# Ordering of the residual, bias and layer-norm steps on the Vector engine in the final node-update pipeline of the GNN layer kernel

A Trainium2 kernel in raw Bass, reviewed for correctness before it was run.

## The reference

~~~python
import numpy as np
import jax
import jax.numpy as jnp
def _softmax(x, axis=-1):
    return jax.nn.softmax(x, axis=axis)
def _gelu(x):
    return jax.nn.gelu(x, approximate=True)
def _silu(x):
    return jax.nn.silu(x)
def _sigmoid(x):
    return jax.nn.sigmoid(x)
def _layernorm(x, axis=-1, eps=1e-05):
    m = jnp.mean(x, axis=axis, keepdims=True)
    v = jnp.var(x, axis=axis, keepdims=True)
    return (x - m) / jnp.sqrt(v + eps)
def _scatter_add(tgt, idx, src, axis=0):
    return tgt.at[idx].add(src)
def _segment_sum(src, seg, n):
    return jax.ops.segment_sum(src, seg, n)
kernel_name = 'mk_gnn_resnorm_d1_gnn_r8_42d599'
def setup_inputs(seed: int=0):
    np.random.seed(seed)
    _w = jnp.asarray
    def _rec_inputs():
        import jax
        import jax.numpy as jnp
        _gk = jax.random.key(seed)
        x = -0.000202 + 1 * jax.random.normal(jax.random.fold_in(_gk, 1), (6250, 128), jnp.float32)
        src = jax.random.randint(jax.random.fold_in(_gk, 2), (100000,), 0, 6250, jnp.int32)
        dst = jnp.minimum((6250 * jax.random.uniform(jax.random.fold_in(_gk, 3), (100000,)) ** 2.0).astype(jnp.int32), 49999)
        _o = jnp.argsort(dst, stable=True)
        src = src[_o]
        dst = dst[_o]
        return (x, src, dst)
    x, src, dst = _rec_inputs()
    def _L0_gnn_setup():
        import jax, jax.numpy as jnp
        import numpy as np
        N_NODES = 6250
        N_EDGES = 100000
        NODE_DIM = 128
        HIDDEN = 256
        def _glorot(key, shape):
            fan_in, fan_out = (shape[0], shape[1])
            lim = np.sqrt(6.0 / (fan_in + fan_out)).astype(np.float32)
            return jax.random.uniform(key, shape, jnp.float32, -lim, lim)
        key = jax.random.key(seed)
        ks = jax.random.split(key, 12)
        node_features = jax.random.normal(ks[0], (N_NODES, NODE_DIM), jnp.float32)
        edge_index = jax.random.randint(ks[1], (2, N_EDGES), 0, N_NODES, jnp.int64)
        return {'node_features': node_features, 'edge_index': edge_index, 'Wm1': _glorot(ks[2], (2 * NODE_DIM, HIDDEN)), 'bm1': jnp.zeros((HIDDEN,), jnp.float32), 'Wm2': _glorot(ks[3], (HIDDEN, HIDDEN)), 'bm2': jnp.zeros((HIDDEN,), jnp.float32), 'Wm3': _glorot(ks[4], (HIDDEN, NODE_DIM)), 'bm3': jnp.zeros((NODE_DIM,), jnp.float32), 'Wn1': _glorot(ks[5], (2 * NODE_DIM, HIDDEN)), 'bn1': jnp.zeros((HIDDEN,), jnp.float32), 'Wn2': _glorot(ks[6], (HIDDEN, NODE_DIM)), 'bn2': jnp.zeros((NODE_DIM,), jnp.float32)}
    _L0_gnn_all = _L0_gnn_setup()
    _L0_gnn_in = {k: v for k, v in _L0_gnn_all.items() if k in ('Wm1', 'bm1', 'Wm2', 'bm2', 'Wm3', 'bm3', 'Wn1', 'bn1', 'Wn2', 'bn2')}
    del _L0_gnn_all
    return {'x': x, 'src': src, 'dst': dst, 'L0_gnn_Wm1': _L0_gnn_in['Wm1'], 'L0_gnn_bm1': _L0_gnn_in['bm1'], 'L0_gnn_Wm2': _L0_gnn_in['Wm2'], 'L0_gnn_bm2': _L0_gnn_in['bm2'], 'L0_gnn_Wm3': _L0_gnn_in['Wm3'], 'L0_gnn_bm3': _L0_gnn_in['bm3'], 'L0_gnn_Wn1': _L0_gnn_in['Wn1'], 'L0_gnn_bn1': _L0_gnn_in['bn1'], 'L0_gnn_Wn2': _L0_gnn_in['Wn2'], 'L0_gnn_bn2': _L0_gnn_in['bn2']}
def reference(x, src, dst, L0_gnn_Wm1, L0_gnn_bm1, L0_gnn_Wm2, L0_gnn_bm2, L0_gnn_Wm3, L0_gnn_bm3, L0_gnn_Wn1, L0_gnn_bn1, L0_gnn_Wn2, L0_gnn_bn2):
    import jax
    import jax.numpy as jnp
    def _L0_gnn_ref(node_features, edge_index, Wm1, bm1, Wm2, bm2, Wm3, bm3, Wn1, bn1, Wn2, bn2):
        import jax, jax.numpy as jnp
        import numpy as np
        N_NODES = 6250
        N_EDGES = 100000
        NODE_DIM = 128
        HIDDEN = 256
        def _glorot(key, shape):
            fan_in, fan_out = (shape[0], shape[1])
            lim = np.sqrt(6.0 / (fan_in + fan_out)).astype(np.float32)
            return jax.random.uniform(key, shape, jnp.float32, -lim, lim)
        num_nodes = node_features.shape[0]
        row, col = (edge_index[0], edge_index[1])
        msg_in = jnp.concatenate([node_features[row], node_features[col]], axis=-1)
        h = jax.nn.relu(msg_in @ Wm1 + bm1)
        h = jax.nn.relu(h @ Wm2 + bm2)
        messages = h @ Wm3 + bm3
        agg = jax.ops.segment_sum(messages, col, num_segments=num_nodes)
        count = jax.ops.segment_sum(jnp.ones((messages.shape[0],), messages.dtype), col, num_segments=num_nodes)
        agg = agg / jnp.clip(count, 1.0)[:, None]
        node_in = jnp.concatenate([node_features, agg], axis=-1)
        upd = jax.nn.relu(node_in @ Wn1 + bn1) @ Wn2 + bn2
        return node_features + upd
    edge_index = jnp.stack([src, dst])
    x = _layernorm(x + _L0_gnn_ref(x, edge_index, L0_gnn_Wm1, L0_gnn_bm1, L0_gnn_Wm2, L0_gnn_bm2, L0_gnn_Wm3, L0_gnn_bm3, L0_gnn_Wn1, L0_gnn_bn1, L0_gnn_Wn2, L0_gnn_bn2), axis=-1)
    return x
_drawn_inputs = setup_inputs
def setup_inputs(seed=0):
    import zlib
    import numpy as np
    out = dict(_drawn_inputs(seed))
    spreads = {'L0_gnn_bm1': (0.0, 0.79),
     'L0_gnn_bm2': (0.0, 0.382),
     'L0_gnn_bm3': (0.0, 0.382),
     'L0_gnn_bn1': (0.0, 0.1),
     'L0_gnn_bn2': (0.0, 0.1)}
    factors = {}
    for name, (base, spread) in spreads.items():
        noise = np.random.default_rng([zlib.crc32(name.encode()), seed]).standard_normal(out[name].shape)
        drawn = base * np.exp(spread * noise) if base else spread * noise
        out[name] = jnp.asarray(drawn.astype(out[name].dtype))
    for name, factor in factors.items():
        out[name] = (out[name] * factor).astype(out[name].dtype)
    return out
~~~

## The kernel before

This version failed with a data race:

~~~text
RaceCondition: Single-core race (core 0)
WRITE(b_tab) without proper synchronization with prior op READ(b_tab) which is DVE instruction #3177, but this WRITE is only synchronized with DVE instructions through #3176.
Prior Instruction I-2669 : DVE TensorScalarPtr wait:S[s_out_stored0]>=352 out=[dt.float32@b_tab_set+8876:[[25088, 128], [1, 128]]] in=[dt.float32@b_tab_set+8588:[[25088, 128], [1, 128]], dt.float32@b_tab_set+8850:[[25088, 128], [1, 1]], dt.float32@b_tab_set+8854:[[25088, 128], [1, 1]]] op0=AluOpType.subtract reverse0=False op1=AluOpType.mult reverse1=False apply_transpose=False is_tensor_scalar_addr=False is_scalar_tensor_tensor=False is_tensor_tensor_scan=False negate_second_output=False  update:S[s_normalised]++1
Current Instruction I-2671 : DVE TensorScalarPtr wait:S[s_update_product]>=47 out=[dt.float32@b_tab_set+8588:[[25088, 128], [1, 128]]] in=[dt.float32@b_tab_set+5888:[[25088, 128], [1, 128]], 2, dt.float32@bank6_set:[[512, 128], [1, 128]]] op0=AluOpType.mult reverse0=False op1=AluOpType.add reverse1=False apply_transpose=False is_tensor_scalar_addr=False is_scalar_tensor_tensor=True is_tensor_tensor_scan=False negate_second_output=False  update:S[s_residual_added]++1
~~~

~~~python
from contextlib import ExitStack
import concourse.bass as bass
from concourse import mybir
F32 = mybir.dt.float32
F32R = mybir.dt.float32r
I32 = mybir.dt.int32
I16 = mybir.dt.int16
ALU = mybir.AluOpType
ACT = mybir.ActivationFunctionType
AX = mybir.AxisListType
P = 128
TB = 2
EB = TB * P
U = 4
EPS = 1e-5
def gnn_layer(nc, x, src, dst, Wm1, bm1, Wm2, bm2, Wm3, bm3, Wn1, bn1, Wn2, bn2, out):
    N, D = x.shape
    (E,) = src.shape
    H = Wm1.shape[1]
    KH = H // P
    NW = -(-N // P)
    NLAST = N - (NW - 1) * P
    NB = -(-E // EB)
    NB = -(-NB // U) * U
    GR = 4
    BG = NB // GR
    NI = NB // U
    PAD_DST = NW * P - 1
    HC = H + 2
    assert D == P and H == 2 * P and BG <= P and NI >= 3 and NW >= 4 and NW * P > N
    a_table = nc.dram_tensor("a_table", [NW * P, H], F32, kind="Internal").ap()
    dst16_dram = nc.dram_tensor("dst16_dram", [NB, EB], I16, kind="Internal").ap()
    win_dram = nc.dram_tensor("win_dram", [NB, 2], I32, kind="Internal").ap()
    with ExitStack() as ctx:
        def sb(name, shape, dt):
            return ctx.enter_context(nc.sbuf_tensor(name, shape, dt))
        def sem(name):
            return ctx.enter_context(nc.semaphore(name))
        b_tab = sb("b_tab", [P, NW, 2, H], F32)
        agg = sb("agg", [P, NW * HC], F32)
        iota16 = sb("iota16", [P, NW * P], I16)
        node_id = sb("node_id", [P, NW], F32)
        src_idx = sb("src_idx", [P, NB * TB], I32)
        dst_col = sb("dst_col", [P, NB * TB], F32)
        win_row = sb("win_row", [1, 2 * (NB + 8)], I32)
        w2 = sb("w2", [P, 2, KH, H], F32R)
        b1_all = sb("b1_all", [P, H], F32)
        b2_rows = sb("b2_rows", [33, H], F32R)
        ones2 = sb("ones2", [33, P], F32R)
        ident = sb("ident", [P, P], F32)
        x_now = sb("x_now", [P, 2, D], F32)
        a_edge = sb("a_edge", [P, U * TB, H], F32)
        idx_now = sb("idx_now", [P, U * TB], I32)
        dst_all = sb("dst_all", [P, 2, 2 * EB], I16)
        onehot_t = sb("onehot_t", [P, EB], F32R)
        b_win = sb("b_win", [P, 2, H], F32R)
        onehot = sb("onehot", [P, TB, P], F32R)
        h1 = sb("h1", [P, 2, 2, KH * EB], F32R)
        h2_hi = sb("h2_hi", [P, 2, TB, HC], F32R)
        h2_lo = sb("h2_lo", [P, 2, TB, H], F32R)
        bank = [ctx.enter_context(nc.psum_tensor(f"bank{i}", [P, 512], F32)) for i in range(8)]
        wab = h1[:, 0, :, :]
        xh = h2_lo[:, 0, 0, :].rearrange("p (a n) -> p a n", a=2)
        xl = h2_lo[:, 0, 1, :].rearrange("p (a n) -> p a n", a=2)
        edges_in = a_edge[:, :, :].rearrange("p a h -> p (a h)").bitcast(I32)
        def carve(region, at, cols):
            return region[:, at:at + cols], at + cols
        x_in, at = carve(agg, 0, NW * P)
        x_in = x_in.rearrange("p (w d) -> p w d", w=NW)
        w_stage, at = carve(agg, at, 4 * H)
        edges_f, at = carve(agg, at, 2 * GR * EB)
        edges16, at = carve(agg, at, GR * EB // 2)
        edges16 = edges16.bitcast(I16)
        a_out, at = carve(agg, at, 2 * H)
        a_out = a_out.rearrange("p (a h) -> p a h", a=2)
        b_tmp, at = carve(agg, at, 2 * H)
        b_tmp = b_tmp.rearrange("p (a h) -> p a h", a=2)
        b2_in, at = carve(agg, at, H)
        b2_hi, at = carve(agg, at, H)
        minmax, at = carve(agg, at, 2 * GR)
        minmax_i, at = carve(agg, at, 2 * GR)
        minmax_i = minmax_i.bitcast(I32)
        win_i, at = carve(agg, at, 2 * GR)
        win_i = win_i.bitcast(I32)
        assert at <= NW * HC
        fin = b_tab[:, :, :, :].rearrange("p w a h -> p (w a h)")
        f_x, at = carve(fin, 0, NW * P)
        f_x = f_x.rearrange("p (w d) -> p w d", w=NW)
        def pair(at, cols):
            v, at = carve(fin, at, 2 * cols)
            return v.rearrange("p (a c) -> p a c", a=2), at
        f_mean, at = pair(at, HC)
        f_rec, at = pair(at, 4)
        f_feat, at = pair(at, 3 * P)
        f_row, at = pair(at, P)
        f_msg, at = pair(at, P)
        f_hid, at = pair(at, H)
        f_y, at = pair(at, D)
        f_bn, at = pair(at, 16)
        f_out, at = pair(at, D)
        w3, at = carve(fin, at, KH * D)
        wn1, at = carve(fin, at, 2 * H)
        wn2, at = carve(fin, at, KH * D)
        bn2_all, at = carve(fin, at, D)
        b3_row, at = carve(fin, at, D)
        bn1_col, at = carve(fin, at, KH)
        assert at <= NW * 2 * H
        w3, wn1, wn2 = (v.rearrange("p (k d) -> p k d", k=2) for v in (w3, wn1, wn2))
        s_w = sem("s_weights_loaded")
        s_x = sem("s_x_loaded")
        s_edges = sem("s_edges_loaded")
        s_pad = sem("s_padding_set")
        s_zeros = sem("s_ident_zeroed")
        s_const = sem("s_constants")
        s_hi = sem("s_weights_hi")
        s_split = sem("s_weights_split")
        s_ef = sem("s_edges_as_float")
        s_mm = sem("s_min_max")
        s_wi = sem("s_min_max_int")
        s_win = sem("s_windows_found")
        s_d16 = sem("s_dst16_made")
        s_scr = sem("s_scratch_stored")
        s_row = sem("s_win_row_loaded")
        s_et = sem("s_edges_transposed")
        s_ec = sem("s_edge_columns")
        s_xn = sem("s_x_in_slot")
        s_xt = sem("s_x_transposed")
        s_xh = sem("s_x_hi")
        s_xl = sem("s_x_lo")
        s_ab = sem("s_ab_product")
        s_ac = sem("s_a_copied")
        s_as = [sem(f"s_a_stored{k}") for k in range(2)]
        s_bt = sem("s_b_biased")
        s_bh = sem("s_b_hi")
        s_bl = sem("s_b_lo")
        s_zero = sem("s_agg_zeroed")
        s_idx = sem("s_idx_copied")
        s_g = [sem(f"s_gathered{t}") for t in range(U * TB)]
        s_da = [sem(f"s_dst_all{c}") for c in range(2)]
        s_ta = sem("s_a_transposed")
        s_ot = sem("s_onehot_t_made")
        s_bw = sem("s_b_win_copied")
        s_ex = sem("s_expanded")
        s_h1h = sem("s_h1_hi")
        s_h1l = sem("s_h1_lo")
        s_w2 = sem("s_h2_product")
        s_h2h = sem("s_h2_hi")
        s_h2l = sem("s_h2_lo")
        s_oh = sem("s_onehot_made")
        s_sg = sem("s_segments_summed")
        s_end = sem("s_sums_complete")
        s_fz = sem("s_final_x_zeroed")
        s_fx = sem("s_final_loaded")
        s_f1 = sem("s_count_clamped")
        s_f2 = sem("s_count_inverted")
        s_fm = sem("s_mean")
        s_fxn = sem("s_final_x_in_slot")
        s_fmt = sem("s_mean_transposed")
        s_fc = sem("s_features_copied")
        s_fr = sem("s_mask_row")
        s_fg = sem("s_message_product")
        s_fa = sem("s_message_copied")
        s_fh = sem("s_hidden_product")
        s_fhr = sem("s_hidden_relu")
        s_fu = sem("s_update_product")
        s_fy = sem("s_residual_added")
        s_fb = sem("s_update_biased")
        s_fn = sem("s_bn_stats")
        s_fv = sem("s_mean_variance")
        s_fe = sem("s_variance_eps")
        s_fs = sem("s_std")
        s_fq = sem("s_std_inverted")
        s_fo = sem("s_normalised")
        s_fst = [sem(f"s_out_stored{k}") for k in range(2)]
        def windows(e, step, lag):
            first = lag + 2
            count = (NW - first) // 2
            for w in range(first):
                step(w, w % 2, w // 2)
            with e.Fori(0, count) as i:
                for k in range(2):
                    step(i * 2 + (first + k), (first + k) % 2, i + (first + k) // 2)
            for w in range(first + 2 * count, NW + lag):
                step(w, w % 2, w // 2)
        def live(w, back=0):
            return not isinstance(w, int) or 0 <= w - back < NW
        def used(w, back=0):
            return not isinstance(w, int) or w - back >= 2
        def bodies(e, body):
            body(0)
            with e.Fori(1, NI - 1) as i:
                body(i)
            body(NI - 1)
        def there(i, k):
            return not isinstance(i, int) or 0 <= U * i + k < NB
        def load_windows(e, i):
            vals = nc.values_load_multi_w_load_instructions(
                win_row[0:1, bass.ds(i * (2 * U), 2 * (U + 4))], engines=[e.engine], min_val=0, max_val=NW - 1,
                skip_runtime_bounds_check_because="dst is a node's number")[1]
            return {k: (vals[2 * k + 4], vals[2 * k + 5]) for k in range(-2, U + 2)}
        def further(e, lo, hi, step):
            with e.If(lo < hi):
                with e.Fori(lo + 1, hi + 1) as w:
                    step(w)
        def steps(i):
            return range(U + 2) if isinstance(i, int) and i == NI - 1 else range(U)
        def b_row(w, a):
            return b_tab[:, bass.ds(w, 1), a, :].rearrange("p o h -> p (o h)")
        def row_of(v, w):
            return v[:, bass.ds(w, 1), :].rearrange("p o d -> p (o d)")
        full = E // EB
        assert (GR - 1) * BG <= full
        loads = []
        for n in range(2):
            for g in range(GR):
                rows = min(full - g * BG, BG)
                if rows:
                    loads.append((n, g, 0, rows, EB))
            if E % EB:
                loads.append((n, GR - 1, rows, 1, E % EB))
        block = ctx.enter_context(nc.Block())
        @block.sync
        def _(sp):
            sp.wait_ge(s_pad, 3)
            for n, g, row, rows, edges in loads:
                at, e0 = (n * GR + g) * EB, (g * BG + row) * EB
                sp.dma_start(edges_in[row:row + rows, at:at + edges],
                             (dst, src)[n][e0:e0 + rows * edges].rearrange("(b e) -> b e", e=edges)
                             ).then_inc(s_edges, 16)
            sp.dma_start(x_in[:, 0:NW - 1, :], x[0:(NW - 1) * P, :].rearrange("(w p) d -> p w d", p=P)
                         ).then_inc(s_x, 16)
            sp.dma_start(x_in[0:NLAST, NW - 1, :], x[(NW - 1) * P:N, :]).then_inc(s_x, 16)
            sp.wait_ge(s_win, 1)
            sp.wait_ge(s_d16, 1)
            for g in range(GR):
                sp.dma_start(win_dram[g * BG:(g + 1) * BG, :], win_i[0:BG, 2 * g:2 * g + 2]).then_inc(s_scr, 16)
                sp.dma_start(dst16_dram[g * BG:(g + 1) * BG, :],
                             edges16[0:BG, g * EB:(g + 1) * EB]).then_inc(s_scr, 16)
            sp.wait_ge(s_scr, 32 * GR)
            sp.dma_start(win_row[0:1, 4:4 + 2 * NB], win_dram.rearrange("(o b) c -> o (b c)", o=1)
                         ).then_inc(s_row, 16)
            def store_a(w, k, half):
                if live(w):
                    sp.wait_ge(s_ac, w + 1)
                    sp.dma_start(a_table[bass.ds(w * P, P), :], a_out[:, k, :]).then_inc(s_as[k], 16)
            windows(sp, store_a, 0)
            def body(i):
                for c in range(2):
                    if there(i, -1):
                        sp.wait_ge(s_h1l, i * U + (2 * c - 2))
                    sp.dma_start(dst_all[:, c, :].rearrange("p (b e) -> p b e", b=2),
                                 dst16_dram[bass.ds(i * U + 2 * c, 2), :].partition_broadcast(P)
                                 ).then_inc(s_da[c], 16)
            bodies(sp, body)
            sp.wait_ge(s_end, 1)
            sp.dma_start(f_x[:, 0:NW - 1, :], x[0:(NW - 1) * P, :].rearrange("(w p) d -> p w d", p=P)
                         ).then_inc(s_fx, 16)
            sp.dma_start(w3, Wm3.rearrange("(k p) d -> p k d", p=P)).then_inc(s_fx, 16)
            sp.dma_start(wn1, Wn1.rearrange("(k p) d -> p k d", p=P)).then_inc(s_fx, 16)
            sp.dma_start(wn2, Wn2.rearrange("(k p) d -> p k d", p=P)).then_inc(s_fx, 16)
            sp.dma_start(bn2_all, bn2.partition_broadcast(P)).then_inc(s_fx, 16)
            sp.dma_start(b3_row[0:1, :], bm3.rearrange("(o d) -> o d", o=1)).then_inc(s_fx, 16)
            for k in range(KH):
                sp.dma_start(bn1_col[:, k:k + 1], bn1[k * P:(k + 1) * P].rearrange("(p o) -> p o", o=1)
                             ).then_inc(s_fx, 16)
            sp.wait_ge(s_fz, 1)
            sp.dma_start(f_x[0:NLAST, NW - 1, :], x[(NW - 1) * P:N, :]).then_inc(s_fx, 16)
            def store_out(w, k, half):
                if live(w):
                    sp.wait_ge(s_fo, w + 1)
                    if isinstance(w, int) and w == NW - 1:
                        sp.dma_start(out[(NW - 1) * P:N, :], f_out[0:NLAST, k, :]).then_inc(s_fst[k], 16)
                    else:
                        sp.dma_start(out[bass.ds(w * P, P), :], f_out[:, k, :]).then_inc(s_fst[k], 16)
            windows(sp, store_out, 0)
            for k in range(2):
                sp.wait_ge(s_fst[k], 16 * ((NW + 1 - k) // 2))
        @block.gpsimd
        def _(pool):
            pool.memset(edges_in[:, (GR - 1) * EB:GR * EB], PAD_DST).then_inc(s_pad, 1)
            pool.memset(edges_in[:, (2 * GR - 1) * EB:2 * GR * EB], 0).then_inc(s_pad, 1)
            pool.memset(x_in[:, NW - 1, :], 0.0).then_inc(s_pad, 1)
            pool.memset(ident[:, :], 0.0).then_inc(s_zeros, 1)
            pool.wait_ge(s_zeros, 1)
            pool.affine_select(out=ident[:, :], in_=ident[:, :], compare_op=ALU.not_equal, fill=1.0,
                               base=0, pattern=[[-1, P]], channel_multiplier=1).then_inc(s_const, 1)
            pool.memset(ones2[:, :].bitcast(F32), 1.0).then_inc(s_const, 1)
            pool.memset(b2_rows[:, :].bitcast(F32), 0.0).then_inc(s_const, 1)
            pool.memset(h2_hi[:, :, :, H:HC].bitcast(F32), 1.0).then_inc(s_const, 1)
            pool.iota(node_id[:, :], pattern=[[P, NW]], base=0, channel_multiplier=1,
                      allow_small_or_imprecise_dtypes=True).then_inc(s_const, 1)
            pool.iota(iota16[:, :], pattern=[[1, NW * P]], base=0, channel_multiplier=0,
                      allow_small_or_imprecise_dtypes=True).then_inc(s_const, 1)
            pool.memset(win_row[0:1, 0:4], 0).then_inc(s_const, 1)
            pool.memset(win_row[0:1, 4 + 2 * NB:2 * (NB + 8)], 0).then_inc(s_const, 1)
            pool.wait_ge(s_x, 32)
            def tables(w, k, half):
                if live(w):
                    if used(w):
                        pool.wait_ge(s_xt, w - 1)
                    pool.tensor_copy(x_now[:, k, :], row_of(x_in, w)).then_inc(s_xn, 1)
                if live(w, 2):
                    pool.wait_ge(s_bh, w - 1)
                    pool.tensor_tensor(b_row(w - 2, 1), b_tmp[:, k, :], b_row(w - 2, 0), ALU.subtract
                                       ).then_inc(s_bl, 1)
            windows(pool, tables, 2)
            for k in range(2):
                pool.wait_ge(s_as[k], 16 * ((NW + 1 - k) // 2))
            pool.wait_ge(s_ec, 2 * GR)
            def body(i):
                for k in range(U):
                    if there(i, -1):
                        pool.wait_ge(s_ta, i * U + (k - U + 1))
                    own = idx_now[:, k * TB:(k + 1) * TB]
                    pool.tensor_copy(own, src_idx[:, bass.ds(i * (U * TB) + k * TB, TB)]).then_inc(s_idx, 1)
                    pool.wait_ge(s_idx, i * U + (k + 1))
                    for t in range(k * TB, (k + 1) * TB):
                        pool.indirect_dma_start(a_edge[:, t, :], None, a_table,
                                                bass.IndirectOffsetOnAxis(ap=idx_now[:, t:t + 1], axis=0)
                                                ).then_inc(s_g[t], 16)
            bodies(pool, body)
            pool.wait_ge(s_end, 1)
            pool.memset(f_x[:, NW - 1, :], 0.0).then_inc(s_fz, 1)
            pool.wait_ge(s_fx, 16 * 9)
            def final(w, k, half):
                if live(w):
                    if used(w):
                        pool.wait_ge(s_fmt, w - 1)
                    pool.tensor_copy(x_now[:, k, :], row_of(f_x, w)).then_inc(s_fxn, 1)
            windows(pool, final, 0)
        @block.scalar
        def _(act):
            act.dma_start(w_stage[:, 0:2 * H].rearrange("p (k h) -> p k h", k=2),
                          Wm1.rearrange("(k p) h -> p k h", p=P)).then_inc(s_w, 16)
            act.dma_start(w_stage[:, 2 * H:4 * H].rearrange("p (k h) -> p k h", k=2),
                          Wm2.rearrange("(k p) h -> p k h", p=P)).then_inc(s_w, 16)
            act.dma_start(b1_all[:, :], bm1.partition_broadcast(P)).then_inc(s_w, 16)
            act.dma_start(b2_in[0:33, :], bm2.partition_broadcast(33)).then_inc(s_w, 16)
            act.wait_ge(s_w, 64)
            act.wait_ge(s_const, 8)
            act.copy(wab[:, 0, :], w_stage[:, 0:2 * H]).then_inc(s_hi, 1)
            act.copy(w2[:, 0, :, :].rearrange("p k h -> p (k h)"), w_stage[:, 2 * H:4 * H]).then_inc(s_hi, 1)
            act.copy(b2_hi[0:33, :].bitcast(F32R), b2_in[0:33, :]).then_inc(s_hi, 1)
            act.copy(b2_rows[0:1, :], b2_in[0:1, :]).then_inc(s_hi, 1)
            def tables(w, k, half):
                if live(w):
                    act.wait_ge(s_xt, w + 1)
                    if used(w):
                        act.wait_ge(s_ab, w - 1)
                    act.copy(xh[:, k, :], bank[k][:, 0:P]).then_inc(s_xh, 1)
                if live(w, 1):
                    act.wait_ge(s_ab, w)
                    if used(w, 1):
                        act.wait_ge(s_as[1 - k], ((w - 1) // 2 if isinstance(w, int) else half - 1 + k) * 16)
                    act.copy(a_out[:, 1 - k, :], bank[3 - k][:, 0:H]).then_inc(s_ac, 1)
                    act.wait_ge(s_bt, w)
                    act.copy(b_row(w - 1, 0).bitcast(F32R), b_tmp[:, 1 - k, :]).then_inc(s_bh, 1)
            windows(act, tables, 1)
            act.wait_ge(s_bl, NW)
            act.wait_ge(s_row, 16)
            pairs = act.alloc_register("expanded_pairs_act")
            act.reg_mov(pairs, 0)
            def copy_b(w):
                act.copy(b_win[:, :, :].rearrange("p a h -> p (a h)"),
                         b_tab[:, bass.ds(w, 1), :, :].rearrange("p o a h -> p (o a h)")).then_inc(s_bw, 1)
                act.reg_add(pairs, pairs, 1)
            def copy_b_when_free(w):
                act.wait_ge(s_ex, pairs)
                copy_b(w)
            def body(i):
                win = load_windows(act, i)
                if isinstance(i, int) and i == 0:
                    copy_b(win[0][0])
                for k in steps(i):
                    if there(i, k):
                        further(act, *win[k], copy_b_when_free)
                        if there(i, k + 1):
                            copy_b_when_free(win[k + 1][0])
                        else:
                            act.wait_ge(s_ex, pairs)
                        act.activation(h1[:, k % 2, 0, :], bank[k % 2][:, :], ACT.Relu).then_inc(s_h1h, 1)
                    if there(i, k - 1):
                        act.wait_ge(s_w2, i * U + k)
                        act.activation(h2_hi[:, (k - 1) % 2, :, 0:H],
                                       bank[2 + (k - 1) % 2][:, :].rearrange("p (t h) -> p t h", t=TB),
                                       ACT.Relu).then_inc(s_h2h, 1)
            bodies(act, body)
            def final(w, k, half):
                if live(w, 1):
                    act.wait_ge(s_fg, w)
                    act.copy(f_msg[:, 1 - k, :], bank[3 - k][:, 0:P]).then_inc(s_fa, 1)
                if live(w, 2):
                    act.wait_ge(s_fh, w - 1)
                    if used(w, 2):
                        act.wait_ge(s_fu, w - 3)
                    for h in range(KH):
                        act.activation(f_hid[:, k, h * P:(h + 1) * P], bank[4 + k][:, h * P:(h + 1) * P],
                                       ACT.Relu, bias=bn1_col[:, h:h + 1]).then_inc(s_fhr, 1)
                if live(w):
                    act.wait_ge(s_fmt, w + 1)
                    if used(w):
                        act.wait_ge(s_fh, w - 1)
                    act.copy(f_feat[:, k, :], bank[k][:, 0:3 * P]).then_inc(s_fc, 1)
                if live(w, 3):
                    act.wait_ge(s_fe, w - 2)
                    act.activation(f_bn[:, 1 - k, 9:10], f_bn[:, 1 - k, 8:9], ACT.Sqrt).then_inc(s_fs, 1)
            act.wait_ge(s_fx, 16 * 9)
            windows(act, final, 3)
        @block.vector
        def _(dve):
            dve.wait_ge(s_const, 8)
            dve.wait_ge(s_hi, 4)
            dve.tensor_tensor(wab[:, 1, :], w_stage[:, 0:2 * H], wab[:, 0, :].bitcast(F32), ALU.subtract
                              ).then_inc(s_split, 1)
            dve.tensor_tensor(w2[:, 1, :, :].rearrange("p k h -> p (k h)"), w_stage[:, 2 * H:4 * H],
                              w2[:, 0, :, :].rearrange("p k h -> p (k h)").bitcast(F32), ALU.subtract
                              ).then_inc(s_split, 1)
            dve.tensor_tensor(b2_rows[32:33, :], b2_in[32:33, :], b2_hi[32:33, :], ALU.subtract
                              ).then_inc(s_split, 1)
            dve.wait_ge(s_edges, 16 * len(loads))
            dve.tensor_copy(edges_f[0:BG, :], edges_in[0:BG, :]).then_inc(s_ef, 1)
            dve.tensor_copy(edges16[0:BG, :], edges_in[0:BG, 0:GR * EB]).then_inc(s_d16, 1)
            dve.wait_ge(s_ef, 1)
            dst_f = edges_f[0:BG, 0:GR * EB].rearrange("b (g e) -> b g e", g=GR)
            for n, op in enumerate((ALU.min, ALU.max)):
                dve.tensor_reduce(minmax[0:BG, n:2 * GR:2], dst_f, AX.X, op).then_inc(s_mm, 1)
            dve.wait_ge(s_mm, 2)
            dve.tensor_copy(minmax_i[0:BG, :], minmax[0:BG, :]).then_inc(s_wi, 1)
            dve.wait_ge(s_wi, 1)
            dve.tensor_single_scalar(win_i[0:BG, :], minmax_i[0:BG, :], 7, ALU.arith_shift_right
                                     ).then_inc(s_win, 1)
            for n, col in enumerate((dst_col, src_idx)):
                for g in range(GR):
                    dve.wait_ge(s_et, n * GR + g + 1)
                    dve.tensor_copy(col[:, g * BG * TB:(g + 1) * BG * TB].rearrange("p (b t) -> p t b", t=TB),
                                    bank[n * GR + g][:, 0:TB * BG].rearrange("p (t b) -> p t b", t=TB)
                                    ).then_inc(s_ec, 1)
            def tables(w, k, half):
                if live(w):
                    dve.wait_ge(s_xh, w + 1)
                    dve.tensor_tensor(xl[:, k, :], bank[k][:, 0:P], xh[:, k, :].bitcast(F32), ALU.subtract
                                      ).then_inc(s_xl, 1)
                if live(w, 1):
                    dve.wait_ge(s_ac, w)
                    if used(w, 1):
                        dve.wait_ge(s_bl, w - 2)
                    dve.tensor_tensor(b_tmp[:, 1 - k, :], bank[3 - k][:, H:2 * H], b1_all[:, :], ALU.add
                                      ).then_inc(s_bt, 1)
            windows(dve, tables, 1)
            dve.wait_ge(s_bl, NW)
            for k in range(2):
                dve.wait_ge(s_as[k], 16 * ((NW + 1 - k) // 2))
            dve.wait_ge(s_row, 16)
            made_t = dve.alloc_register("expanded_pairs_dve")
            made = dve.alloc_register("summed_pairs_dve")
            dve.reg_mov(made_t, 0)
            dve.reg_mov(made, 0)
            def onehot_t_of(k, w):
                at = k % 2 * EB
                dve.tensor_scalar(onehot_t[:, :], dst_all[:, k % U // 2, at:at + EB], node_id[:, bass.ds(w, 1)],
                                  None, ALU.is_equal).then_inc(s_ot, 1)
                dve.reg_add(made_t, made_t, 1)
            def onehot_t_when_free(k, w):
                dve.wait_ge(s_ex, made_t)
                onehot_t_of(k, w)
            def onehot_of(i, k, w):
                for t in range(TB):
                    ins = dve.tensor_scalar(onehot[:, t, :], iota16[:, bass.ds(w * P, P)],
                                            dst_col[:, bass.ds(i * (U * TB) + (k * TB + t), 1)],
                                            None, ALU.is_equal)
                ins.then_inc(s_oh, 1)
                dve.reg_add(made, made, 1)
            def add_sums(w):
                dve.wait_ge(s_sg, made)
                sums = agg[:, bass.ds(w * HC, HC)]
                dve.tensor_tensor(sums, bank[4][:, 0:HC], sums, ALU.add)
            def body(i):
                win = load_windows(dve, i)
                if isinstance(i, int) and i == 0:
                    dve.wait_ge(s_da[0], 16)
                    onehot_t_of(0, win[0][0])
                    dve.memset(agg[:, :], 0.0).then_inc(s_zero, 1)
                    dve.wait_ge(s_zero, 1)
                for k in steps(i):
                    if there(i, k):
                        further(dve, *win[k], lambda w: onehot_t_when_free(k, w))
                        if there(i, k + 1):
                            if (k + 1) % 2 == 0:
                                dve.wait_ge(s_da[(k + 1) % U // 2], i * 16 + 16 * ((k + 1) // U + 1))
                            onehot_t_when_free(k + 1, win[k + 1][0])
                        dve.wait_ge(s_h1h, i * U + (k + 1))
                        dve.scalar_tensor_tensor(h1[:, k % 2, 1, :], bank[k % 2][:, :], 0.0,
                                                 h1[:, k % 2, 0, :].bitcast(F32), ALU.max, ALU.subtract
                                                 ).then_inc(s_h1l, 1)
                    if there(i, k - 1):
                        dve.wait_ge(s_h2h, i * U + k)
                        dve.scalar_tensor_tensor(h2_lo[:, (k - 1) % 2, :, :],
                                                 bank[2 + (k - 1) % 2][:, :].rearrange("p (t h) -> p t h", t=TB),
                                                 0.0, h2_hi[:, (k - 1) % 2, :, 0:H].bitcast(F32),
                                                 ALU.max, ALU.subtract).then_inc(s_h2l, 1)
                    if there(i, k - 2):
                        lo, hi = win[k - 2]
                        with dve.If(lo < hi):
                            with dve.Fori(lo, hi) as w:
                                add_sums(w)
                                onehot_of(i, k - 2, w + 1)
                        add_sums(hi)
                    if there(i, k - 1):
                        onehot_of(i, k - 1, win[k - 1][0])
            bodies(dve, body)
            dve.engine_nop().then_inc(s_end, 1)
            def final(w, k, half):
                if live(w):
                    cnt = agg[:, bass.ds(w * HC + H, 1)]
                    dve.tensor_scalar(f_rec[:, k, 0:1], cnt, 1.0, None, ALU.max).then_inc(s_f1, 1)
                    dve.wait_ge(s_f1, w + 1)
                    dve.reciprocal(f_rec[:, k, 1:2], f_rec[:, k, 0:1]).then_inc(s_f2, 1)
                    dve.wait_ge(s_f2, w + 1)
                    if used(w):
                        dve.wait_ge(s_fmt, w - 1)
                    dve.tensor_scalar(f_mean[:, k, :], agg[:, bass.ds(w * HC, HC)], f_rec[:, k, 1:2], None,
                                      ALU.mult).then_inc(s_fm, 1)
                if live(w, 3):
                    dve.wait_ge(s_fu, w - 2)
                    y = f_y[:, 1 - k, :]
                    bn = f_bn[:, 1 - k, :]
                    dve.scalar_tensor_tensor(y, row_of(f_x, w - 3), 2.0, bank[7 - k][:, 0:D], ALU.mult, ALU.add).then_inc(s_fy, 1)
                    dve.wait_ge(s_fy, w - 2)
                    dve.tensor_tensor(y, y, bn2_all, ALU.add).then_inc(s_fb, 1)
                    dve.wait_ge(s_fb, w - 2)
                    dve.bn_stats(bn[:, 0:6], y).then_inc(s_fn, 1)
                    dve.wait_ge(s_fn, w - 2)
                    dve.bn_aggr(bn[:, 6:8], bn[:, 0:6]).then_inc(s_fv, 1)
                    dve.wait_ge(s_fv, w - 2)
                    dve.tensor_scalar(bn[:, 8:9], bn[:, 7:8], EPS, None, ALU.add).then_inc(s_fe, 1)
                if live(w):
                    dve.wait_ge(s_fc, w + 1)
                    if used(w):
                        dve.wait_ge(s_fg, w - 1)
                    dve.tensor_copy(f_row[0:1, k, :], bank[k][0:1, 3 * P:4 * P]).then_inc(s_fr, 1)
                if live(w, 4):
                    dve.wait_ge(s_fs, w - 3)
                    bn = f_bn[:, k, :]
                    dve.reciprocal(bn[:, 10:11], bn[:, 9:10]).then_inc(s_fq, 1)
                    dve.wait_ge(s_fq, w - 3)
                    if used(w, 4):
                        dve.wait_ge(s_fst[k], ((w - 4) // 2 if isinstance(w, int) else half - 2) * 16)
                    dve.tensor_scalar(f_out[:, k, :], f_y[:, k, :], bn[:, 6:7], bn[:, 10:11],
                                      ALU.subtract, ALU.mult).then_inc(s_fo, 1)
            dve.wait_ge(s_fx, 16 * 9)
            windows(dve, final, 4)
        @block.tensor
        def _(pe):
            pe.wait_ge(s_const, 8)
            pe.wait_ge(s_ef, 1)
            for n in range(2):
                for g in range(GR):
                    for t in range(TB):
                        at = (n * GR + g) * EB + t * P
                        ins = pe.transpose(bank[n * GR + g][:, t * BG:(t + 1) * BG], edges_f[0:BG, at:at + P],
                                           ident[0:BG, 0:BG])
                    ins.then_inc(s_et, 1)
            pe.wait_ge(s_ec, 2 * GR)
            pe.wait_ge(s_split, 3)
            def tables(w, k, half):
                if live(w):
                    if used(w):
                        pe.wait_ge(s_xl, w - 1)
                    pe.wait_ge(s_xn, w + 1)
                    pe.transpose(bank[k][:, 0:P], x_now[:, k, :], ident[:, :]).then_inc(s_xt, 1)
                if live(w, 1):
                    pe.wait_ge(s_xl, w)
                    if used(w, 1):
                        pe.wait_ge(s_ac, w - 2)
                        pe.wait_ge(s_bt, w - 2)
                    j = 1 - k
                    pe.matmul(bank[2 + j][:, :], xh[:, j, :], wab[:, 0, :], start=True, stop=False)
                    pe.matmul(bank[2 + j][:, :], xh[:, j, :], wab[:, 1, :], start=False, stop=False)
                    pe.matmul(bank[2 + j][:, :], xl[:, j, :], wab[:, 0, :], start=False, stop=True
                              ).then_inc(s_ab, 1)
            windows(pe, tables, 1)
            pe.wait_ge(s_row, 16)
            pe.wait_ge(s_ac, NW)
            pe.wait_ge(s_bt, NW)
            expanded = pe.alloc_register("expanded_pairs_pe")
            summed = pe.alloc_register("summed_pairs_pe")
            pe.reg_mov(expanded, 0)
            pe.reg_mov(summed, 0)
            def expand(k, last=False):
                pe.reg_add(expanded, expanded, 1)
                pe.wait_ge(s_ot, expanded)
                pe.wait_ge(s_bw, expanded)
                for h in range(KH):
                    for a in range(2):
                        ins = pe.matmul(bank[k % 2][:, h * EB:(h + 1) * EB], b_win[:, a, h * P:(h + 1) * P],
                                        onehot_t[:, :], start=False, stop=True, skip_group_check=True)
                ins.then_inc(s_ex, 1)
            def sum_segments(k):
                pe.reg_add(summed, summed, 1)
                pe.wait_ge(s_oh, summed)
                for t in range(TB):
                    pe.matmul(bank[4][:, 0:HC], onehot[:, t, :], h2_hi[:, k % 2, t, :], start=(t == 0),
                              stop=False, skip_group_check=True)
                    ins = pe.matmul(bank[4][:, 0:H], onehot[:, t, :], h2_lo[:, k % 2, t, :], start=False,
                                    stop=(t == TB - 1), skip_group_check=True)
                ins.then_inc(s_sg, 1)
            def body(i):
                win = load_windows(pe, i)
                for k in steps(i):
                    if there(i, k):
                        for t in range(TB):
                            pe.wait_ge(s_g[k * TB + t], i * 16 + 16)
                            for h in range(KH):
                                ins = pe.matmul(bank[k % 2][:, h * EB + t * P:h * EB + (t + 1) * P],
                                                a_edge[:, k * TB + t, h * P:(h + 1) * P], ident[:, :],
                                                start=(t == 0 and h == 0), stop=False, is_transpose=True,
                                                skip_group_check=True)
                        ins.then_inc(s_ta, 1)
                        expand(k)
                        further(pe, *win[k], lambda w: expand(k))
                    if there(i, k - 1):
                        j = (k - 1) % 2
                        pe.wait_ge(s_h1l, i * U + k)
                        for t in range(TB):
                            to = bank[2 + j][:, t * H:(t + 1) * H]
                            pe.matmul(to, ones2[:, :], b2_rows[:, :], start=(t == 0), stop=False,
                                      skip_group_check=True)
                            for a, b in ((0, 0), (0, 1), (1, 0)):
                                for h in range(KH):
                                    ins = pe.matmul(to, h1[:, j, a, h * EB + t * P:h * EB + (t + 1) * P],
                                                    w2[:, b, h, :], start=False, stop=(a == 1 and h == KH - 1),
                                                    skip_group_check=True)
                        ins.then_inc(s_w2, 1)
                    if there(i, k - 2):
                        pe.wait_ge(s_h2l, i * U + (k - 1))
                        sum_segments(k - 2)
                        further(pe, *win[k - 2], lambda w: sum_segments(k - 2))
            bodies(pe, body)
            pe.wait_ge(s_fx, 16 * 9)
            def final(w, k, half):
                if live(w):
                    pe.wait_ge(s_fm, w + 1)
                    if used(w):
                        pe.wait_ge(s_fc, w - 1)
                        pe.wait_ge(s_fr, w - 1)
                    for h in range(KH):
                        pe.transpose(bank[k][:, h * P:(h + 1) * P], f_mean[:, k, h * P:(h + 1) * P], ident[:, :])
                    pe.wait_ge(s_fxn, w + 1)
                    pe.transpose(bank[k][:, 2 * P:3 * P], x_now[:, k, :], ident[:, :])
                    pe.transpose(bank[k][0:2, 3 * P:4 * P], f_mean[:, k, H:HC], ident[:, :]).then_inc(s_fmt, 1)
                j = 1 - k
                if live(w, 1):
                    pe.wait_ge(s_fc, w)
                    pe.wait_ge(s_fr, w)
                    if used(w, 1):
                        pe.wait_ge(s_fa, w - 2)
                    for h in range(KH):
                        pe.matmul(bank[2 + j][:, 0:P], w3[:, h, :], f_feat[:, j, h * P:(h + 1) * P],
                                  start=(h == 0), stop=False)
                    pe.matmul(bank[2 + j][:, 0:P], b3_row[0:1, :], f_row[0:1, j, :], start=False, stop=True
                              ).then_inc(s_fg, 1)
                if live(w, 2):
                    pe.wait_ge(s_fa, w - 1)
                    if used(w, 2):
                        pe.wait_ge(s_fhr, w * 2 - 6)
                    for h in range(KH):
                        to = bank[4 + k][:, h * P:(h + 1) * P]
                        pe.matmul(to, wn1[:, 0, h * P:(h + 1) * P], f_feat[:, k, 2 * P:3 * P],
                                  start=True, stop=False)
                        ins = pe.matmul(to, wn1[:, 1, h * P:(h + 1) * P], f_msg[:, k, :], start=False, stop=True)
                    ins.then_inc(s_fh, 1)
                if live(w, 3):
                    pe.wait_ge(s_fhr, w * 2 - 4)
                    if used(w, 3):
                        pe.wait_ge(s_fy, w - 4)
                    for h in range(KH):
                        ins = pe.matmul(bank[6 + j][:, 0:D], f_hid[:, j, h * P:(h + 1) * P], wn2[:, h, :],
                                        start=(h == 0), stop=(h == KH - 1))
                    ins.then_inc(s_fu, 1)
            windows(pe, final, 3)
_INS = ["x", "src", "dst"] + ["L0_gnn_" + n for n in
                              ("Wm1", "bm1", "Wm2", "bm2", "Wm3", "bm3", "Wn1", "bn1", "Wn2", "bn2")]
def kernel(**inputs):
    import numpy as np
    import concourse.bacc as bacc
    from concourse.bass_utils import run_bass_kernel_spmd
    nc = bacc.Bacc("TRN2", target_bir_lowering=False, num_devices=1)
    arrays, args = {}, []
    for name in _INS:
        a = np.ascontiguousarray(inputs[name])
        arrays[f"in_{name}"] = a
        args.append(nc.dram_tensor(f"in_{name}", a.shape, mybir.dt.from_np(a.dtype), kind="ExternalInput").ap())
    shape = inputs["x"].shape
    args.append(nc.dram_tensor("out_0", shape, F32, kind="ExternalOutput").ap())
    gnn_layer(nc, *args)
    r = run_bass_kernel_spmd(nc, [arrays], core_ids=[0])
    return r.results[0]["out_0"]
~~~

## The change

The kernel computes one message-passing layer with residual and layer norm. It builds per-node tables, processes sorted edges in blocks of 256, sums messages with one-hot matmuls into `agg`, and finishes with a software pipeline over 49 node windows. The revision makes the Vector engine wait on `s_fo` before it writes a new residual into a slot of `f_y`. The row two windows earlier is then known to have been normalised out of that slot.

~~~diff
--- before.py
+++ after.py
@@ -521,8 +521,10 @@
                     dve.tensor_scalar(f_mean[:, k, :], agg[:, bass.ds(w * HC, HC)], f_rec[:, k, 1:2], None,
                                       ALU.mult).then_inc(s_fm, 1)
                 if live(w, 3):
                     dve.wait_ge(s_fu, w - 2)
+                    if used(w, 3):
+                        dve.wait_ge(s_fo, w - 4)
                     y = f_y[:, 1 - k, :]
                     bn = f_bn[:, 1 - k, :]
                     dve.scalar_tensor_tensor(y, row_of(f_x, w - 3), 2.0, bank[7 - k][:, 0:D], ALU.mult, ALU.add).then_inc(s_fy, 1)
                     dve.wait_ge(s_fy, w - 2)
~~~

## The check

The check is the build for the chip, then a run in the instruction-level simulator with its race detector on. The run must end, and the outputs must be finite and agree with the reference within bounds. The ways it can end:

A. it passes
B. a data race: two accesses to the same memory (SBUF, PSUM or DRAM) that nothing orders, a PSUM bank conflict among them
C. a semaphore race: a wait that different increments can meet, or an increment or clear that is not ordered with a wait and can change what the wait sees
D. deadlock or hang: instructions wait on each other for ever, whether the build finds the cycle, the simulator stops, or the run times out
E. NaN or inf turns up in an output or on the way
F. wrong values: finite, but they differ from the reference by more than the check allows
G. a read of memory that was never written or still holds another tile's data, or an access out of bounds
H. the build refuses the kernel: no space, an operand or instruction that the hardware rules do not allow, or a check of the builder such as low-precision accumulation
I. the chip stops the program with an error

## The review, before the run

**The changed wait.** With N=6250, NW=49. In `final` on the Vector engine, trip w writes row r=w-3 into `f_y` slot 1-k. The slot's last occupant is row w-5.

That row's last reader is the normalise in the `live(w, 4)` block of trip w-1, which raises `s_fo` to w-4. `dve.wait_ge(s_fo, w - 4)` therefore names exactly that instruction. It stands earlier in the same queue, so the wait cannot deadlock.

`used(w, 3)` first holds at w=5 and waits for 1, which trip 4 supplied. The loop covers w=6..47, and its first wait is for 2. `s_fo` has one incrementing engine, and SP only reads it.

**Why only the tail failed.** For w≤48 the `live(w)` block runs first. Its `dve.wait_ge(s_f1, w + 1)` waits on an instruction issued after the normalise, so the slot was covered by accident.

At w=49 that block disappears. The report fits: `s_update_product` >=47 is w=49, and the earlier reader waited for 352=16·22, which is row 44 at w=48. The new wait there is 45, row 44's own increment. At w=50 and w=51 the waits are 46 and 47, for rows 45 and 46.

**Other slots in trips 49 to 52.**
- `bn[:, 0:6]`: the last reader is `bn_aggr`, waited through `s_fv`.
- `bn[:, 6:8]` and `bn[:, 10:11]`: the last reader is the same normalise, so the new wait or the later `s_fy` wait covers them.
- `bn[:, 8:9]`: ScalarE's Sqrt reads it. `s_fs` of row w-5 was waited in trip w-1.
- `bn[:, 9:10]`: ScalarE writes after `s_fe` of the new row, which follows the waited `s_fq` of the old row.
- `f_out`: `s_fst[k]` is awaited at 22·16 for rows 44 and 45, 23·16 for rows 46 and 47, and 24·16 for row 48. Each equals the earlier stores in that slot, and one store per semaphore is in flight.
- PSUM banks 6 and 7: PE waits `s_fy` >= w-4 before overwriting, and the Vector engine waits `s_fu` before reading.
- Banks 0 and 1: the Vector engine copies the bank to `f_row` only after `s_fc`, so it does not meet ScalarE's read of the same bank. PE waits for both.
- `f_msg`, `f_hid`, `f_feat`: guarded by the previous trip's `s_fh` wait, `s_fu` >= w-3 and `s_fh` >= w-1. These also hold in the tail.

**Liveness in the tail.** PE at w=49 needs `s_fc` 49, `s_fr` 49, `s_fa` 48, `s_fhr` 94 and `s_fy` 45, all produced by trips ≤48. SP ends on 25·16 and 24·16, which match 25 even and 24 odd rows.

**Main loop.** The earlier run passed through it under the detector, but its values were never compared.
- Pairs are counted alike on all engines: one for `lo`, plus `lo+1..hi`.
- The add/one-hot sequence alternates correctly. `win[-2]..win[5]` fit the 800-entry `win_row`.
- Padding edges go to node 6271 in window 48, which is never stored.
- In the expand bank only the first transpose has start. Later transposes find clear bits and overwrite, and `expand` then accumulates. The Trainium skill's PSUM page says an fp32 transpose does set the bits.
- In `sum_segments`, start on t=0 covers all 258 columns.

**Numerics.** F32R operands are split into hi and lo parts with three products, and one-hots are exact. Mean before Wm3 is valid because that layer is linear, and b3 is gated by count·(1/count). `2x + upd + bn2` matches x + (x + upd). Population variance, eps, Sqrt and reciprocal match the reference.

**Initialisation and build.** `f_x` rows 106..127 of window 48 are zeroed before the partial load. The added line has the same symbolic form as `s_fq, w - 3`, so the builder has nothing new to refuse.

**Least trusted.** Trips 49 to 52 deserve the least trust, since the accidental ordering vanishes there and the last run stopped at the first of them. Each slot listed for them was closed above. The uncompared numerics come second.

Chances: A 0.91, B 0.03, C 0.01, D 0.01, E 0.01, F 0.02, G 0.005, H 0.004, I 0.001.

Forecast: A.

## The result

The version passed the check.

## Why

The change adds one wait to the Vector engine's residual step, and the two versions differ only by that wait. Without it the detector reported the residual's write to `f_y` against an earlier normalise that reads the slot, with nothing ordering the two. With it the whole check passed.

**The slot.** In trip w the residual for row w-3 goes to `f_y[:, 1 - k, :]`. The previous row in that slot is w-5. Its last reader is `dve.tensor_scalar(f_out[:, k, :], f_y[:, k, :], ...)` in trip w-1, which raises `s_fo` to w-4. The new `dve.wait_ge(s_fo, w - 4)` names exactly that reader.

**Which trip failed.** The report's current instruction waits for `S[s_update_product]>=47`. From `dve.wait_ge(s_fu, w - 2)` this is w=49, row 46, slot 0. The prior instruction waited for `S[s_out_stored0]>=352`, which is 16·22, so w=48 and row 44.

NW is 49, so w=49 is the first trip in which `live(w)` is false on this engine. Up to w=48 the `live(w)` block waits on `s_f1` for an instruction that follows the normalise in the queue, and this ordered the old read by accident. The report's "through #3176", one short of the normalise, fits a last wait on the reciprocal through `s_fq`.

**The remaining tail trips.** At w=49, 50 and 51 the new waits ask for 45, 46 and 47. Those are the counts left by rows 44, 45 and 46, and each normalise stands earlier in the queue.

**The head.** `used(w, 3)` first holds at w=5, where the wait is for 1 and trip 4 has supplied it. The loop runs from w=6 to 47 and its first wait is for 2. Only the Vector engine raises `s_fo`, so no other increment can meet the wait.

**Neighbouring buffers.**
- `bn[:, 6:8]` and `bn[:, 10:11]` have the same last reader, so the new wait covers them.
- `f_out` is held by the `s_fst[k]` wait: 22·16, 22·16, 23·16, 23·16 and 24·16 for w=48 to 52.
- Banks 6 and 7 are held by PE's `pe.wait_ge(s_fy, w - 4)` and the Vector engine's `s_fu` wait.

**Small slips that would break it (not run).**
- `w - 3` would ask for the normalise of row w-4. That instruction stands later in the same trip of the same queue, so the Vector engine would wait on itself.
- `w - 5` would name row w-6, in the other slot, and leave the reported pair unordered.
- The same wait placed after `scalar_tensor_tensor` would come too late.

**Numerics.** The earlier failure shows no values, so the pass is the first evidence for them. The main loop, the hi/lo products, the count column and the layer norm together gave finite results within the bounds.

**Not settled.** No part was run alone, so the pass does not show how much accuracy margin the hi/lo splits give. It does not show what the wait costs in time. It also does not show whether the earlier version would have produced wrong numbers: the detector reported a missing order, and no corrupted value is shown.

## On a chip

The skill's VectorE page measures stale same-engine reads after writes, but not a later instruction's write overtaking an earlier instruction's read, so whether the old code would have gone wrong on silicon is open. The rounding of the F32R operands on a chip and the real timing of the gathers and stores are also open; nothing shown settles them.

## The review in hindsight

The forecast was right. The decisive step was finding the last reader of the slot and matching its increment: row w-5 is normalised in trip w-1 and leaves `s_fo` at w-4, the number the new line waits for.

The second useful step was explaining why the old code failed first at w=49. The `live(w)` block's wait on `s_f1` had been covering the slot and then dropped out. That turned a vague worry about the tail into a list of trips 49 to 52, checked with numbers for `f_y` and `f_out`, and by last reader and wait for `bn` and banks 0, 1, 6 and 7.

One sentence is loose: "Padding edges go to node 6271 in window 48, which is never stored". The node is not stored, but window 48 is stored for its first 106 rows through `f_out[0:NLAST, k, :]`. The conclusion does not depend on it.

## What to carry to other kernels

In a software pipeline with a drain, check every reused slot in the trips where the early stages are switched off. A wait in a vanished stage may have been the only thing ordering an old read before a new write, even on one engine. For a wait added as a repair, work out the last reader of the slot on each engine and the count it leaves. Then confirm that an increment raised by the waiting engine itself stands earlier in its queue, and that one raised by another engine does not depend on the wait, and check the first trip, the loop's first trip and each tail trip with numbers.
